# Group-normalised shifted-window mixing followed by convolved multi-head linear attention

A Trainium2 kernel in raw Bass, and a series of changes to it. Each change is traced through the code, then its result is given.

The kernel runs as phases; `window_mixing`, `projections`, `convolved_heads` and `output` are printed, each with one instruction block per engine and intermediate results kept in DRAM scratch. In `window_mixing`, PE transposes padded windows into `t_ps`, ACT copies them to `xT`, PE mixes them head by head into `m_ps`, and transposes the result back into `k_ps` while DVE drains both and prepares the next image's group norm through `stat_ps`. In `convolved_heads`, each of 128 steps takes `raw` data that ACT copies into a high part `dh`, from which a subtraction makes the low part `dl`, and PE convolves them into `c_ps`. Semaphores do the ordering between engines: a "full" count tells a reader that a buffer is written, and a "taken" count tells the writer that it has been read. In `over_image_pairs` and `over_head_pairs` the first and last loop bodies are unrolled and the middle ones run in a `Fori` loop.

## The inputs

The reference program's inputs, by name, type and shape:

~~~text
x: float32 [8, 256, 64, 64]
L0_conv_w: float32 [16, 64, 64]
L0_conv_b: float32 [16, 64]
L1_conv_w_qkv: float32 [768, 256]
L1_conv_w_dw: float32 [768, 1, 5, 5]
L1_conv_w_pw: float32 [768, 8, 1, 1]
L1_conv_w_proj: float32 [256, 512]
L1_conv_bn_gamma: float32 [256]
L1_conv_bn_beta: float32 [256]
L1_conv_bn_mean: float32 [256]
L1_conv_bn_var: float32 [256]
~~~

## The kernel

This version passes the check below. Parts that the changes do not touch are left out, as marked.

~~~python
from contextlib import ExitStack
import concourse.bass as bass
from concourse import mybir
F32 = mybir.dt.float32
F32R = mybir.dt.float32r
ALU = mybir.AluOpType
ACT = mybir.ActivationFunctionType
AX = mybir.AxisListType
P = 128
B, C, H, W = 8, 256, 64, 64
CT = C // P
GN_CH = 8
GN_EPS = 1e-5
WS, SHIFT, MIX_HEADS = 8, 4, 16
MIX_CH = C // MIX_HEADS
WIN_ROWS = (H + WS) // WS
PAIRS = (W + WS + 15) // 16
PAD_W = PAIRS * 16
WR = 3
GROUPS = WIN_ROWS // WR
GP = WR * PAIRS
FILLS = (GP + 1) // 2
D = 8
AH = 32
HT = P // D
QT = 6
NB = 16
PBK = NB + 1
PN = PBK * PBK
NPH = 16
POS = NB * NB
TAP = 8
BN_EPS = 1e-5
ATT_EPS = 1e-15
KT = 4
VW = P + 1
def at_least(eng, sem, value):
    if isinstance(value, int) and value <= 0:
        return
    eng.wait_ge(sem, value)
class Own:
    def __init__(self, eng, start):
        self.eng, self.start = eng, start
    def wait_ge(self, sem, value):
        if not isinstance(value, int):
            self.eng.wait_ge(self.start, 1)
        self.eng.wait_ge(sem, value)
def over_image_pairs(eng, body):
    body(0, False)
    with eng.Fori(1, B // 2 - 1) as i:
        body(i, False)
    body(B // 2 - 1, True)
class Chain:
    def __init__(self, eng, sem):
        self.eng, self.sem, self.base, self.n = eng, sem, 0, 0
    def __call__(self, ins):
        self.n += 1
        ins.then_inc(self.sem, 1)
        self.eng.wait_ge(self.sem, self.base + self.n)
def norm_moments(dve, bst, x, pieces):
    for ct, k in pieces:
        last = dve.bn_stats(bst[:, ct, k, :], x[:, ct, 512 * k:512 * k + 512])
    return last
def norm_scale(dve, chain, b, T, mv, bst, stat_ps, sem):
    def moments():
        for ct in range(CT):
# ... lines 67 to 74 left out
    def variance():
        dve.wait_ge(sem["group_sum"], 2 * b + 2)
        dve.tensor_scalar(T["ve"][:, :], stat_ps[:, 2:4], GN_EPS, None, ALU.add).then_inc(sem["var"], 1)
    def scale():
        dve.wait_ge(sem["std"], b + 1)
# ... lines 80 to 88 left out
NORM_CHAIN = 7
CONST_STEPS = 7 + NPH
def norm_group_sums(pe, b, T, mv, stat_ps, gavg, sem):
    def means():
        pe.wait_ge(sem["moments"], 2 * b + 1)
        pe.matmul(stat_ps[:, 0:2], gavg[:, :], mv[:, :, 0], start=True, stop=True).then_inc(sem["group_sum"], 1)
    def variances():
        pe.wait_ge(sem["moments"], 2 * b + 2)
        pe.matmul(stat_ps[:, 2:4], gavg[:, :], T["vc"][:, :], start=True, stop=True).then_inc(sem["group_sum"], 1)
    return means, variances
def norm_std(act, b, T, sem):
    act.wait_ge(sem["var"], b + 1)
    act.activation(T["std"][:, :], T["ve"][:, :], ACT.Sqrt).then_inc(sem["std"], 1)
def norm_tiles(sb, sem_of, tag):
    T = {n: sb(f"{tag}_{n}", [P, CT], F32) for n in
# ... lines 104 to 106 left out
def make_constants(nc, ctx, two_phases, K):
    def sb(name, shape, dt=F32):
        return ctx.enter_context(nc.sbuf_tensor(name, shape, dt))
# ... lines 110 to 114 left out
    K["x_stored"] = [[ctx.enter_context(nc.semaphore(f"x_stored{i}_{g}")) for g in range(GROUPS)] for i in range(2)]
    K["taps_out"] = ctx.enter_context(nc.semaphore("taps_out"))
    K["taps_sorted"] = ctx.enter_context(nc.semaphore("taps_sorted"))
# ... lines 118 to 120 left out
    K["pw_loaded"], K["bn_loaded"] = (ctx.enter_context(nc.semaphore(n)) for n in ("pw_loaded", "bn_loaded"))
    K["qkv_stored"] = [ctx.enter_context(nc.semaphore(f"qkv_stored{i}")) for i in range(4)]
    K["wq_loaded"] = ctx.enter_context(nc.semaphore("wq_loaded"))
    K["p_mv"] = sb("pmv", [P, CT, 2])
    K["p_norm"] = norm_tiles(sb, lambda name: ctx.enter_context(nc.semaphore(name)), "p")
    K["images"] = [two_phases.enter_context(nc.sbuf_tensor(f"image{i}", [P, CT, H * W], F32)) for i in range(2)]
    K["w_qkv"] = two_phases.enter_context(nc.sbuf_tensor("wq_raw", [P, QT, C], F32))
    done = K["const_done"] = ctx.enter_context(nc.semaphore("const_done"))
# ... lines 129 to 151 left out
def window_mixing(nc, K, x_in, w_mix, b_mix, w_qkv, w_dw, x1_dram, taps_dram):
    with ExitStack() as ctx:
        def sb(name, shape, dt=F32):
            return ctx.enter_context(nc.sbuf_tensor(name, shape, dt))
        def psum(name, shape):
            return ctx.enter_context(nc.psum_tensor(name, shape, F32))
        def sem(name):
            return ctx.enter_context(nc.semaphore(name))
# ... lines 160 to 168 left out
        dw = sb("dw", [P, QT, 25])
        flip = sb("flip", [P, 25])
        shifted = sb("shifted", [P, NPH, TAP * TAP])
        side = sb("side", [P, 2])
        bias = sb("mix_bias", [P, MIX_HEADS])
        bst = sb("mbst", [P, CT, 8, 6])
        mv = sb("mmv", [P, CT, 2])
        T, ns = norm_tiles(sb, sem, "m")
        def norm_of(b):
            if isinstance(b, int) and b == B:
                return 0, K["p_norm"][0], K["p_mv"], K["p_norm"][1]
            return b, T, mv, ns
        t_ps = psum("t_ps", [P, 3, 512])
        m_ps = psum("m_ps", [P, 2, 512])
        k_ps = psum("k_ps", [P, 3, 512])
        stat_ps = t_ps[:, 2, 0:4]
        w_loaded, w_zero, b_loaded, b_ready = sem("w_loaded"), sem("w_zero"), sem("b_loaded"), sem("b_ready")
        b_turned = sem("b_turned")
        w_turned, w_ready = sem("w_turned"), sem("w_ready")
        pad_zero = sem("pad_zero")
        dw_loaded, dw_laid, taps_out = sem("dw_loaded"), sem("dw_laid"), K["taps_out"]
        LOAD_ROWS = ((0, 16), (16, 40), (40, 64))
        STORE_ROWS = ((0, 20), (20, 44), (44, 64))
        x_loaded = [[sem(f"x_loaded{i}_{g}") for g in range(GROUPS)] for i in range(2)]
        x_stored = K["x_stored"]
        t_full, t_taken = sem("t_full"), sem("t_taken")
        m_full, m_taken = sem("m_full"), sem("m_taken")
        k_full, k_taken = sem("k_full"), sem("k_taken")
        xn_ready = sem("xn_ready")
        counted = sem("m_counted")
        N_T, N_M, N_K = GROUPS * FILLS, GROUPS * MIX_HEADS // 2, 3 * WIN_ROWS
        def load_matrices(eng, w):
            for r in range(WS):
                p0 = 16 * r + 8 * w
                eng.dma_start(w_in[p0:p0 + 8, :, :], w_mix[:, 8 * r:8 * r + 8, :].rearrange("h i j -> i h j"))\
                    .then_inc(w_loaded, 16)
        block = ctx.enter_context(nc.Block())
        @block.sync
        def _(sp):
            load_matrices(sp, 0)
            sp.dma_start(b_raw[:, :], b_mix[:, :]).then_inc(b_loaded, 16)
            for t in range(QT):
                src = w_qkv.rearrange("(h k c) i -> k h c i", k=3, c=D)[t // 2, HT * (t % 2):HT * (t % 2) + HT, :, :]
                sp.dma_start(K["w_qkv"][:, t, :], src).then_inc(K["wq_loaded"], 16)
                rows = w_dw.rearrange("(h k c) i y x -> k h c (i y x)", k=3, c=D)[t // 2, HT * (t % 2):HT * (t % 2) + HT, :, :]
                sp.dma_start(dw[:, t, :], rows).then_inc(dw_loaded, 16)
            def body(i, last):
                for par in range(2):
                    b = 2 * i + par
                    for g in range(GROUPS):
                        y0, y1 = STORE_ROWS[g]
                        sp.wait_ge(k_taken, N_K * b + 3 * WR * (g + 1))
                        sp.dma_start(x1_dram[b, :, W * y0:W * y1].rearrange("(t p) n -> p t n", p=P),
                                     x[par][:, :, W * y0:W * y1]).then_inc(x_stored[par][g], 16)
# ... lines 223 to 255 left out
            def body(i, last):
                for par in range(2):
                    load(2 * i + par, i, par)
# ... lines 259 to 261 left out
        def _(act):
            load_matrices(act, 1)
            act.wait_ge(b_loaded, 16)
            act.activation(b_wide[:, :].rearrange("h (r w c) -> h r w c", w=2, c=8),
                           b_raw[:, :].rearrange("h (r c) -> h r c", c=8).unsqueeze(2).broadcast_to([MIX_HEADS, WS, 2, WS]),
                           ACT.Copy).then_inc(b_ready, 1)
            act.wait_ge(b_turned, 1)
            act.activation(bias[:, :], k_ps[:, 0, 0:MIX_HEADS], ACT.Copy).then_inc(b_ready, 1)
            for f in range(MIX_HEADS // 4):
                act.wait_ge(w_turned, f + 1)
                act.activation(wT[:, 4 * f:4 * f + 4, :].rearrange("p h m -> p (h m)"), (t_ps, m_ps)[f // 2][:, f % 2, :],
                               ACT.Copy).then_inc(w_ready, 1)
            def normalise(b, par):
                act.wait_ge(ns["scale"], b + 1)
# ... lines 276 to 286 left out
                act.wait_ge(xn_ready, b + 1)
                act.activation(T["used"][:, 0:1], T["sc"][:, 0:1], ACT.Copy).then_inc(ns["scaled"], 1)
            norm_std(act, 0, T, ns)
            act.wait_ge(pad_zero, 1)
            normalise(0, 0)
            def body(i, last_body):
                for par in range(2):
                    b = 2 * i + par
                    for g in range(GROUPS):
                        at_least(act, m_full, N_M * b + (MIX_HEADS // 2) * (g - 1))
                        for f in range(FILLS):
                            n = FILLS * g + f
                            np_ = min(2, GP - 2 * f)
                            act.wait_ge(t_full, N_T * b + n + 1)
                            act.activation(xT[:, (g + par) % 2, 2 * f:2 * f + np_, :].rearrange("p a c -> p (a c)"),
                                           t_ps[:, n % 3, 0:np_ * C], ACT.Copy).then_inc(t_taken, 1)
                    image, Tn, _, nsn = norm_of(b + 1)
                    norm_std(act, image, Tn, nsn)
                    if not (last_body and par == 1):
                        normalise(b + 1, 1 - par)
            over_image_pairs(act, body)
        @block.tensor
        def _(pe):
            pe.wait_ge(b_ready, 1)
            pe.wait_ge(K["const_done"], CONST_STEPS)
            pe.transpose(k_ps[:, 0, 0:MIX_HEADS], b_wide[:, :], K["ident"][0:MIX_HEADS, 0:MIX_HEADS]).then_inc(b_turned, 1)
            pe.wait_ge(w_zero, 3)
            for f in range(MIX_HEADS // 4):
                for j in range(4):
                    last = pe.transpose((t_ps, m_ps)[f // 2][:, f % 2, P * j:P * j + P], w_raw[:, 4 * f + j, :],
                                        K["ident"][:, :])
                last.then_inc(w_turned, 1)
            for link in norm_group_sums(pe, 0, T, mv, stat_ps, K["gavg"], ns):
                link()
            pe.wait_ge(w_ready, MIX_HEADS // 4)
            def turn(b, g):
                for f in range(FILLS):
                    n = FILLS * g + f
                    at_least(pe, t_taken, N_T * b + n - 2)
                    for a in range(2 * f, min(2 * f + 2, GP)):
                        wy, q = WR * g + a // PAIRS, a % PAIRS
                        for ct in range(CT):
                            o = (a - 2 * f) * C + ct * P
                            last = pe.transpose(t_ps[:, n % 3, o:o + P],
                                                xpad[:, ct, q, WS * wy:WS * wy + WS, :].rearrange("p r c -> p (r c)"), K["ident"][:, :])
                    last.then_inc(t_full, 1)
            def mix(b, g, par, between={}):
                for hp in range(MIX_HEADS // 2):
                    if hp in between:
                        between[hp]()
                    n = (MIX_HEADS // 2) * g + hp
                    if hp == 0:
                        pe.wait_ge(t_taken, N_T * b + FILLS * (g + 1))
                    at_least(pe, m_taken, N_M * b + n - 1)
                    for j in range(2):
                        h = 2 * hp + j
                        last = pe.matmul(m_ps[:, n % 2, j * GP * MIX_CH:(j + 1) * GP * MIX_CH], wT[:, h, :],
                                         xT[:, (g + par) % 2, :, MIX_CH * h:MIX_CH * h + MIX_CH],
                                         start=True, stop=True)
                    last.then_inc(m_full, 1)
            def turn_back(b, g, par, r):
                wy = WR * g + r
                pe.wait_ge(m_taken, N_M * b + (MIX_HEADS // 2) * (g + 1))
                for u in range(3):
                    at_least(pe, k_taken, N_K * b + 3 * wy + u - 2)
                    for q, ct in ([(q, u) for q in range(4)] if u < CT else [(4, 0), (4, 1)]):
                        o = P * q if u < CT else P * ct
                        last = pe.transpose(k_ps[:, u, o:o + P], yT[:, (g + par) % 2, PAIRS * r + q, P * ct:P * ct + P],
                                            K["ident"][:, :])
                    last.then_inc(k_full, 1)
            def body(i, last_body):
                for par in range(2):
                    b = 2 * i + par
                    pe.wait_ge(xn_ready, b + 1)
                    turn(b, 0)
                    turn(b, 1)
                    mix(b, 0, par)
                    turn(b, 2)
                    rows = {3 + 2 * r: (lambda r=r: turn_back(b, 0, par, r)) for r in range(WR)}
                    image, Tn, mvn, nsn = norm_of(b + 1)
                    means, variances = norm_group_sums(pe, image, Tn, mvn, stat_ps, K["gavg"], nsn)
                    def means_after_pairs():
                        pe.wait_ge(t_taken, N_T * (b + 1))
                        means()
                    rows.update({2: means_after_pairs, 4: variances})
                    mix(b, 1, par, rows)
                    mix(b, 2, par, {2 + 2 * r: (lambda r=r: turn_back(b, 1, par, r)) for r in range(WR)})
                    for r in range(WR):
                        turn_back(b, 2, par, r)
            over_image_pairs(pe, body)
        @block.vector
        def _(dve):
            chain = Chain(dve, ns["chain"])
            PIECES = [[(ct, k) for ct in range(CT) for k in range(W * y0 // 512, W * y1 // 512)] for y0, y1 in LOAD_ROWS]
            def moments(b, par, i, g, parts=None):
                if (parts is None or parts[0] == 0) and not (isinstance(b, int) and b == B):
                    dve.wait_ge(x_loaded[par][g], 16 * (i + 1))
# ... lines 384 to 439 left out
            def body(i, last_body):
                for par in range(2):
                    b = 2 * i + par
                    npar, ni = (1, i) if par == 0 else (0, i + 1)
                    moments(b + 1, npar, ni, 0)
                    add_bias(b, 0, par, {2 + k: (lambda k=k: moments(b + 1, npar, ni, 1, [k])) for k in range(6)})
                    moments(b + 1, npar, ni, 2)
                    image, Tn, mvn, nsn = norm_of(b + 1)
                    start, centre, variance, scale = norm_scale(dve, Chain(dve, nsn["chain"]), image, Tn, mvn, bst, stat_ps, nsn)
                    start()
                    between = {2: centre, 4: variance, 6: scale}
                    between.update({3 + 2 * r: (lambda r=r: add_row(b, 0, par, r)) for r in range(WR)})
                    add_bias(b, 1, par, between)
                    add_bias(b, 2, par, {2 + 2 * r: (lambda r=r: add_row(b, 1, par, r)) for r in range(WR)})
                    for r in range(WR):
                        add_row(b, 2, par, r)
            over_image_pairs(dve, body)
def projections(nc, K, x1_dram, qkv_dram, w_pw, bn_in, taps_dram, sorted_dram):
    with ExitStack() as ctx:
        def sb(name, shape, dt=F32):
            return ctx.enter_context(nc.sbuf_tensor(name, shape, dt))
        def psum(name, shape):
            return ctx.enter_context(nc.psum_tensor(name, shape, F32))
        def sem(name):
            return ctx.enter_context(nc.semaphore(name))
        NCH = 8
        TILES = (2, 4, 3, 5, 0, 1)
# ... lines 467 to 499 left out
        def place(n):
            return 2 * (n // 4) + n % 2
# ... lines 502 to 514 left out
        def _(sp):
            for t in range(QT):
                rows = w_pw.rearrange("(h k o) c y x -> k h o (c y x)", k=3, o=D)[t // 2, HT * (t % 2):HT * (t % 2) + HT, :, :]
                sp.dma_start(K["pw_raw"][:, t, :], rows).then_inc(K["pw_loaded"], 16)
            with nc.allow_non_contiguous_dma(reason="256 values each"):
                for n, v in bn_in.items():
                    sp.dma_start(K["bn"][n][:, :], v.rearrange("(t p) -> p t", p=P)).then_inc(K["bn_loaded"], 16)
            sp.wait_ge(K["taps_out"], 16 * QT)
            for p in range(NPH):
                src = taps_dram.rearrange("t (h c) p n -> p c (t h) n", c=D)[p, :, :, :]
                sp.dma_start(sorted_dram[D * p:D * p + D, :, :], src).then_inc(K["taps_sorted"], 16)
            for par in range(2):
                for g in range(GROUPS):
                    sp.wait_ge(K["x_stored"][par][g], 16 * (B // 2))
            own = Own(sp, w_loaded)
            def body(i, last):
                for par in range(2):
                    b = 2 * i + par
                    for n in range(NCH):
                        c = place(n)
                        p0 = 4 * ((n // 2 + 2) % 4) + 2 * ((n + 1) % 2)
                        own.wait_ge(staged, NCH * b + n + 1)
                        for t in (2, 4, 3, 5):
                            sp.dma_start(qkv_dram[P * t:P * t + P, p0:p0 + 2, image(i, par), :], stage[:, c, t, :, :])\
                                .then_inc(stored[c], 16)
                        own.wait_ge(q_ready, NCH * b + n + 1)
                        own.wait_ge(q_ready_v, NCH * b + n + 1)
                        for t in (0, 1):
                            sp.dma_start(qkv_dram[P * t:P * t + P, p0:p0 + 2, image(i, par), :], stage[:, c, t, :, :])\
                                .then_inc(stored[c], 16)
            over_image_pairs(sp, body)
        def stage_free(eng, b, n):
            at_least(eng, stored[place(n)], 16 * QT * (2 * b + uses(n)))
        @block.gpsimd
# ... lines 549 to 552 left out
            def body(i, last_body):
                for par in range(2):
                    b = 2 * i + par
                    for n in range(NCH):
                        pool.wait_ge(kv_ready, 2 * (NCH * b + n + 1))
                        pool.wait_ge(kv_ready_v, 2 * (NCH * b + n + 1))
                        stage_free(pool, b, n)
                        pool.tensor_tensor(tick[:, n % 4:n % 4 + 1], K["ident"][:, 0:1], K["ident"][:, 1:2], ALU.add)
                        for j, t in enumerate((2, 4, 3, 5)):
                            last = pool.tensor_copy(inside(t, n), dense(kv[:, n % 2, j, :]))
                        last.then_inc(staged, 1)
            over_image_pairs(pool, body)
        @block.scalar
        def _(act):
            for f in range(3):
                act.wait_ge(w_turned, f + 1)
                act.activation(wh[:, :, P * 2 * f:P * 2 * f + 2 * P], t_ps[:, f % 2, :].rearrange("p (c m) -> p c m", c=CT),
                               ACT.Copy).then_inc(w_split, 1)
                act.wait_ge(w_split, 2 * f + 2)
            def split(b, n, par):
                if n == 0:
                    act.wait_ge(ns["scale"], b + 1)
# ... lines 575 to 582 left out
                if n == NCH - 1:
                    act.activation(T["used"][:, 0:1], T["nb"][:, 0:1], ACT.Copy).then_inc(ns["scaled"], 1)
                at_least(act, o_full, QT * (NCH * b + n - 1))
                act.activation(xh[:, n % 2, :, :], xn[:, n % 2, :, :], ACT.Copy).then_inc(xh_ready, 1)
            def body(i, last_body):
                for par in range(2):
                    b = 2 * i + par
                    split(b, 0, par)
                    for n in range(NCH):
# ... lines 592 to 594 left out
                        def key(u):
                            act.wait_ge(o_full, o0 + 2 * u + 1)
                            if u == 0:
                                at_least(act, staged, NCH * b + n - 1)
                                at_least(act, t_full, 4 * (NCH * b + n - 1))
                            act.activation(kv[:, n % 2, 2 * u, :], o_ps[:, (2 * u) % 3, :], ACT.Copy).then_inc(kv_ready, 1)
                        def turned(u):
                            act.wait_ge(t_full, 4 * (NCH * b + n) + 2 * u + 1)
# ... lines 603 to 611 left out
                        stage_free(act, b, n)
                        act.activation(inside(0, n), dense(o_ps[:, 1, :]), ACT.Copy).then_inc(q_ready, 1)
                        turned(1)
                        if n == 6 and not (last_body and par == 1):
# ... lines 616 to 677 left out
            def body(i, last_body):
                for par in range(2):
                    b = 2 * i + par
                    for n in range(NCH):
                        pe.wait_ge(xh_ready, NCH * b + n + 1)
                        pe.wait_ge(xl_ready, NCH * b + n + 1)
                        for j in range(3):
                            product(b, n, j)
                        turn(b, n, 0)
                        product(b, n, 3)
                        sum_vk(b, n, 0)
                        product(b, n, 4)
                        turn(b, n, 1)
                        product(b, n, 5)
                        sum_vk(b, n, 1)
                        if n == 6 and not (last_body and par == 1):
                            for link in norm_group_sums(pe, b + 1, T, mv, stat_ps, K["gavg"], ns):
                                link()
            over_image_pairs(pe, body)
        @block.vector
        def _(dve):
            chain = Chain(dve, ns["chain"])
            for f in range(3):
                dve.wait_ge(w_split, 2 * f + 1)
                hi = wh[:, :, P * 2 * f:P * 2 * f + 2 * P]
                dve.tensor_tensor(wl[:, :, P * 2 * f:P * 2 * f + 2 * P], t_ps[:, f % 2, :].rearrange("p (c m) -> p c m", c=CT),
                                  hi.bitcast(F32), ALU.subtract).then_inc(w_split, 1)
            def moments(b, par, i, quarter):
                if quarter == 0:
# ... lines 707 to 716 left out
            dve.wait_ge(zeroed, 3)
            def split(b, n):
                dve.wait_ge(xh_ready, NCH * b + n + 1)
                dve.tensor_tensor(xl[:, n % 2, :, :], xn[:, n % 2, :, :], xh[:, n % 2, :, :].bitcast(F32),
                                  ALU.subtract).then_inc(xl_ready, 1)
            def body(i, last_body):
                for par in range(2):
# ... lines 724 to 758 left out
            over_image_pairs(dve, body)
def over_head_pairs(eng, body):
    body(0, False)
    with eng.Fori(1, AH // 2 - 1) as i:
        body(i, False)
    body(AH // 2 - 1, True)
def convolved_heads(nc, K, w_proj, sorted_dram, qkv_dram, yq_dram):
    with ExitStack() as ctx:
        def sb(name, shape, dt=F32):
            return ctx.enter_context(nc.sbuf_tensor(name, shape, dt))
        def psum(name, shape):
            return ctx.enter_context(nc.psum_tensor(name, shape, F32))
        def sem(name):
            return ctx.enter_context(nc.semaphore(name))
        STEPS = B // 2
        TT = TAP * TAP
# ... lines 775 to 793 left out
        sums = sb("sums", [P, AH, B, D + 1])
        c_ps = psum("c_ps", [P, 2, 512])
        kt_ps, vt_ps = psum("kt_ps", [P, 512]), psum("vt_ps", [P, 512])
        vk_ps = psum("yvk_ps", [P, 512])
        s_ps = psum("s_ps", [P, 2, 512])
        pw_loaded, taps_loaded = K["pw_loaded"], [sem(f"taps_loaded{i}") for i in range(2)]
        pr_loaded, std_in, std_out, bn_link = sem("pr_loaded"), sem("bn_var"), sem("bn_std"), sem("bn_chain")
        pr_scaled, pr_turned, pr_ready = sem("pr_scaled"), sem("pr_turned"), sem("pr_ready")
        init, turned, pw_ready = sem("init"), sem("pw_turned"), sem("pw_ready")
        raw_loaded = [sem(f"raw_loaded{i}") for i in range(2)]
        hi_ready, lo_ready = sem("hi_ready"), sem("lo_ready")
        w_prod, w_hi, w_lo = sem("w_prod"), sem("w_hi"), sem("w_lo")
        c_full, q_out, k_out, v_out = sem("c_full"), sem("q_out"), sem("k_out"), sem("v_out")
        kt_full, vt_full = sem("kt_full"), sem("vt_full")
        k_taken, v_taken = sem("yk_taken"), sem("yv_taken")
        vk_full, diag_ready = sem("yvk_full"), sem("diag_ready")
        summed, s_full, s_taken = sem("summed"), sem("s_full"), sem("s_taken")
        stored = [sem(f"yq_stored{i}") for i in range(2)]
        qkv_v = qkv_dram.rearrange("(k h c) p b n -> k h p c (b n)", k=3, c=D)
        yq_v = yq_dram.rearrange("(h d) p b n -> h p d (b n)", d=D)
        block = ctx.enter_context(nc.Block())
        def load_taps(eng, half):
            eng.dma_start(taps[:, :, :].rearrange("p (k a h) n -> p k a (h n)", k=3, a=2)[:, :, half, :],
                          sorted_dram.rearrange("p (k a h) n -> p k a (h n)", k=3, a=2)[:, :, half, :])\
                .then_inc(taps_loaded[half], 16)
        def steps_of(i):
            for hp in range(2):
                for j in range(STEPS):
                    yield hp, 2 * i + hp, j, 2 * STEPS * i + STEPS * hp + j
        @block.sync
        def _(sp):
            own = Own(sp, pr_loaded)
            sp.wait_ge(K["taps_sorted"], 16 * NPH)
            load_taps(sp, 0)
            for c in range(4):
                sp.wait_ge(K["qkv_stored"][c], 16 * QT * 2 * B)
            def store(h, j, s):
                own.wait_ge(q_out, s + 1)
                sp.dma_start(yq_v[h, :, :, 2 * POS * j:2 * POS * j + 2 * POS], qy[:, j % 2, :]).then_inc(stored[j % 2], 16)
            def body(i, last):
                for hp, h, j, s in steps_of(i):
                    if not isinstance(s, int) or s >= 2:
                        own.wait_ge(hi_ready, s - 1)
                        own.wait_ge(lo_ready, s - 1)
                    for k in range(3):
                        sp.dma_start(raw[j % 2][:, k, :], qkv_v[k, h, :, :, 2 * PN * j:2 * PN * j + 2 * PN])\
                            .then_inc(raw_loaded[j % 2], 16)
                    if not isinstance(s, int) or s >= 3:
                        store(h if j == STEPS - 1 else h - 1, (j + 1) % STEPS, s - 3)
# ... lines 843 to 847 left out
        @block.gpsimd
        def _(pool):
            pool.dma_start(pr_raw[:, :, :], w_proj.rearrange("(t p) k -> p t k", p=P)).then_inc(pr_loaded, 16)
            def weights_low(h, par):
                pool.wait_ge(w_hi, h + 1)
                at_least(pool, c_full, 3 * STEPS * (h - 1))
                pool.tensor_tensor(wl[par][:, :, :], wprod[:, :, :, :].rearrange("p k a o -> p k (a o)"),
                                   wh[par][:, :, :].bitcast(F32), ALU.subtract).then_inc(w_lo, 1)
            def split(s, j):
                pool.wait_ge(hi_ready, s + 1)
                pool.tensor_tensor(dl[j % 2][:, :, :], raw[j % 2][:, :, :], dh[j % 2][:, :, :].bitcast(F32), ALU.subtract)\
                    .then_inc(lo_ready, 1)
            pool.wait_ge(raw_loaded[0], 48)
            load_taps(pool, 1)
            weights_low(0, 0)
            pool.wait_ge(lo_ready, 1)
            def body(i, last):
                for hp, h, j, s in steps_of(i):
                    end = last and hp == 1
                    if not (end and j == STEPS - 1):
                        split(s + 1, j + 1)
                    if j == 2 and not end:
                        weights_low(h + 1, 1 - hp)
            over_head_pairs(pool, body)
        @block.scalar
        def _(act):
            act.wait_ge(pw_loaded, 16 * QT)
            act.activation(pw_rep[:, :, :, :], pw_raw[:, :, :].unsqueeze(2).broadcast_to([P, QT, NPH, D]), ACT.Copy)\
                .then_inc(pw_ready, 1)
            act.wait_ge(turned, 1)
            act.activation(pw[:, 0:4 * HT, :].rearrange("p g o -> p (g o)"), c_ps[:, 0, :], ACT.Copy).then_inc(pw_ready, 1)
            act.activation(pw[:, 4 * HT:6 * HT, :].rearrange("p g o -> p (g o)"), c_ps[:, 1, 0:2 * P], ACT.Copy)\
                .then_inc(pw_ready, 1)
            act.wait_ge(std_in, 1)
            act.activation(bn["std"][:, :], bn["ve"][:, :], ACT.Sqrt).then_inc(std_out, 1)
            act.wait_ge(pr_turned, 1)
            act.activation(K["projT"][:, :, :].rearrange("p k c -> p (k c)"), s_ps[:, :, :].rearrange("p a n -> p (a n)"),
                           ACT.Copy).then_inc(pr_ready, 1)
            act.wait_ge(pr_turned, 2)
            act.activation(K["spread"][:, :, :].rearrange("p t c -> p (t c)"), kt_ps[:, :], ACT.Copy).then_inc(pr_ready, 1)
            def weights_high(h, par):
                act.wait_ge(w_prod, h + 1)
                at_least(act, c_full, 3 * STEPS * (h - 1))
                act.activation(wh[par][:, :, :], wprod[:, :, :, :].rearrange("p k a o -> p k (a o)"), ACT.Copy)\
                    .then_inc(w_hi, 1)
            def split(s, j, use):
                act.wait_ge(raw_loaded[j % 2], 48 * use)
                at_least(act, c_full, 3 * (s - 1))
                act.activation(dh[j % 2][:, :, :], raw[j % 2][:, :, :], ACT.Copy).then_inc(hi_ready, 1)
            split(0, 0, 1)
            weights_high(0, 0)
            def body(i, last):
                for hp, h, j, s in steps_of(i):
                    end = last and hp == 1
                    if not (end and j == STEPS - 1):
                        split(s + 1, j + 1, 4 * i + 2 * hp + (j + 1) // 2 + 1)
                    act.wait_ge(c_full, 3 * s + 1)
                    at_least(act, stored[j % 2], 16 * (4 * i + 2 * hp + j // 2))
                    act.activation(qy[:, j % 2, :], c_ps[:, j % 2, :], ACT.Relu).then_inc(q_out, 1)
                    if j == 2 and not end:
                        weights_high(h + 1, 1 - hp)
                    act.wait_ge(c_full, 3 * s + 2)
                    at_least(act, kt_full, s)
                    act.activation(ky[:, :], c_ps[:, (j + 1) % 2, :], ACT.Relu).then_inc(k_out, 1)
                    act.wait_ge(kt_full, s + 1)
                    at_least(act, vk_full, s)
                    act.activation(kT[:, :, :].rearrange("p a c -> p (a c)"), kt_ps[:, :], ACT.Copy).then_inc(k_taken, 1)
            over_head_pairs(act, body)
        @block.tensor
        def _(pe):
# ... lines 918 to 935 left out
            def convolve(s, j, par, kind):
                if kind == 0:
                    pe.wait_ge(lo_ready, s + 1)
                if kind == 0:
                    at_least(pe, k_out, s)
# ... lines 941 to 954 left out
            def turn(s, src, ps, ready, taken, full):
                pe.wait_ge(ready, s + 1)
                at_least(pe, taken, s)
                for a in range(4):
                    last = pe.transpose(ps[:, P * a:P * a + P], src[:, P * a:P * a + P], K["ident"][:, :])
                last.then_inc(full, 1)
# ... lines 961 to 970 left out
            def body(i, last):
                for hp, h, j, s in steps_of(i):
                    prev = not isinstance(s, int) or s >= 1
                    if j == 0:
                        pe.wait_ge(w_lo, h + 1)
                    convolve(s, j, hp, 0)
                    if prev:
                        turn(s - 1, vy, vt_ps, v_out, v_taken, vt_full)
                    convolve(s, j, hp, 1)
                    if prev:
                        sum_vk(s - 1)
                    convolve(s, j, hp, 2)
                    turn(s, ky, kt_ps, k_out, k_taken, kt_full)
# ... lines 984 to 994 left out
        def _(dve):
# ... lines 996 to 1020 left out
            dve.wait_ge(pw_ready, 3)
            dve.wait_ge(taps_loaded[0], 16)
            def weights(h):
                at_least(dve, w_lo, h)
                at_least(dve, w_hi, h)
                tv = taps[:, :, :].rearrange("p (k h) n -> p k h n", k=3)[:, :, bass.ds(h, 1), :]
                pv = pw[:, :, :].rearrange("p (k h) o -> p k h o", k=3)[:, :, bass.ds(h, 1), :]
                tv = tv.rearrange("p k a n -> p k (a n)").unsqueeze(3).broadcast_to([P, 3, TT, D])
                pv = pv.broadcast_to([P, 3, TT, D])
                dve.tensor_tensor(wprod[:, :, :, :], tv, pv, ALU.mult).then_inc(w_prod, 1)
# ... lines 1031 to 1033 left out
                dve.tensor_copy(vT[:, :, 0:P], vt_ps[:, :].rearrange("p (a c) -> p a c", a=4)).then_inc(v_taken, 1)
            def keep_diagonal(h, j, s):
                at = sums[:, bass.ds(h, 1), 2 * j:2 * j + 2, :]
                prod = vk_ps[:, 0:2 * VW].rearrange("p (b n) -> p b n", b=2)
                dve.wait_ge(vk_full, s + 1)
                dve.tensor_tensor(diag[:, :, :], prod[:, :, 0:P], K["gmask"][:, :].unsqueeze(1).broadcast_to([P, 2, P]),
                                  ALU.mult).then_inc(diag_ready, 1)
                dve.tensor_copy(at[:, :, :, D:D + 1], prod[:, :, P:VW].unsqueeze(1)).then_inc(diag_ready, 1)
                dve.wait_ge(diag_ready, 2 * s + 1)
                dve.tensor_reduce(at[:, :, :, 0:D], diag[:, :, :].rearrange("p b (a d) -> p b d a", d=D).unsqueeze(1),
                                  AX.X, ALU.add).then_inc(summed, 1)
            weights(0)
            dve.wait_ge(hi_ready, 1)
            dve.tensor_tensor(dl[0][:, :, :], raw[0][:, :, :], dh[0][:, :, :].bitcast(F32), ALU.subtract).then_inc(lo_ready, 1)
            dve.wait_ge(taps_loaded[1], 16)
            def body(i, last):
                for hp, h, j, s in steps_of(i):
                    end = last and hp == 1
                    if not isinstance(s, int) or s >= 1:
                        turned(s - 1)
                        keep_diagonal(h if j else h - 1, (j - 1) % STEPS, s - 1)
                    if j == 1 and not end:
                        weights(h + 1)
                    dve.wait_ge(c_full, 3 * s + 3)
                    at_least(dve, vt_full, s)
                    dve.tensor_copy(vy[:, :], c_ps[:, j % 2, :]).then_inc(v_out, 1)
# ... lines 1060 to 1073 left out
def output(nc, K, x1_dram, qkv_dram, yq_dram, out_dram):
    with ExitStack() as ctx:
        def sb(name, shape, dt=F32):
            return ctx.enter_context(nc.sbuf_tensor(name, shape, dt))
        def psum(name, shape):
            return ctx.enter_context(nc.psum_tensor(name, shape, F32))
        def sem(name):
            return ctx.enter_context(nc.semaphore(name))
        UNITS, NCH = 4, 8
        HEADS = KT * HT
# ... lines 1084 to 1115 left out
        def units_of(i, last_body):
            for par in range(2):
                b = 2 * i + par
                for u in range(UNITS):
                    yield b, par, u, UNITS * b + u, not (last_body and par == 1)
        def load_q(eng, b, n):
            p0 = 4 * ((n // 2 + 2) % 4) + 2 * ((n + 1) % 2)
            for t in range(2):
# ... lines 1124 to 1133 left out
            def body(i, last_body):
                for par in range(2):
                    b = 2 * i + par
                    if isinstance(b, int) and b == 0:
                        load(1, 1)
                    elif not (last_body and par == 1):
                        own.wait_ge(x_stored[1 - par], 16 * (i + par))
                        load(b + 1, 1 - par)
                    own.wait_ge(z_taken, 2 * NCH * (b + 1))
                    sp.dma_start(out_dram[b, :, :].rearrange("(t p) n -> p t n", p=P), x1[par][:, :, :])\
                        .then_inc(x_stored[par], 16)
# ... lines 1145 to 1175 left out
            def body(i, last_body):
                for b, par, u, g, nxt in units_of(i, last_body):
                    r = 2 * (u % 2)
                    next_y(b, 2 * u, 2 * g, nxt)
                    next_q(b, u, 0, g, nxt)
                    low(2 * g + 1, r + 1)
                    next_q(b, u, 1, g, nxt)
                    next_y(b, 2 * u + 1, 2 * g + 1, nxt)
                    if nxt or u < UNITS - 1:
                        low(2 * g + 2, 2 - r)
            over_image_pairs(pool, body)
        @block.scalar
        def _(act):
# ... lines 1189 to 1203 left out
            def rec_high(g, r):
                act.wait_ge(rec_ready, 2 * g + 2)
                at_least(act, bc_full, 4 * (g - 1))
                act.activation(rh[:, r, :], rec[:, :], ACT.Copy).then_inc(rh_ready, 1)
            def vk_out(b):
                act.wait_ge(vk_turned, b + 1)
                act.activation(vkT[:, :, :].rearrange("p t c -> p (t c)"), f_ps[:, :], ACT.Copy).then_inc(vkT_ready, 1)
            def fold_high(b, par, half):
                act.wait_ge(f_full, 2 * b + half + 1)
# ... lines 1213 to 1233 left out
            def body(i, last_body):
                for b, par, u, g, nxt in units_of(i, last_body):
                    r = 2 * (u % 2)
                    more = nxt or u < UNITS - 1
                    def shift_next(p0):
                        if u >= 2 and nxt:
                            for piece in (p0, p0 + 1):
                                shift(b + 1, 1 - par, i + par + 1, 4 * (u - 2) + piece)
                    def relu_next(c):
                        if nxt or u < UNITS - 2:
                            relu((u + 2) % UNITS, c, r + c, 2 * (2 * i + par) + u // 2 + 2, 2 * g + c)
                    high(2 * g + 1, r + 1, 0)
                    high(2 * g + 1, r + 1, 1)
                    if nxt and u == 1:
                        vk_out(b + 1)
                    if nxt and u >= 2:
                        fold_high(b + 1, 1 - par, u - 2)
                    shift_next(0)
                    if more:
                        rec_high(g + 1, (u + 1) % 2)
                        relu_next(0)
                        high(2 * g + 2, 2 - r, 0)
                        relu_next(1)
                        high(2 * g + 2, 2 - r, 1)
                        shift_next(2)
# ... lines 1259 to 1352 left out
        def _(dve):
# ... lines 1354 to 1368 left out
            def fold_low(b, par, half):
                dve.wait_ge(fh_ready, 2 * b + half + 1)
                dve.tensor_tensor(fl[par][:, 2 * half:2 * half + 2, :].rearrange("p t c -> p (t c)"), f_ps[:, :],
                                  fh[par][:, 2 * half:2 * half + 2, :].rearrange("p t c -> p (t c)").bitcast(F32),
                                  ALU.subtract).then_inc(fl_ready, 1)
            def reciprocals(g, half):
                if half == 0:
# ... lines 1376 to 1381 left out
            def rec_low(g, r):
                dve.wait_ge(rh_ready, g + 1)
                dve.tensor_tensor(rl[:, r, :], rec[:, :], rh[:, r, :].bitcast(F32), ALU.subtract).then_inc(rl_ready, 1)
            def scale(k, r, half):
                dve.wait_ge(bc_full, 2 * k + half + 1)
# ... lines 1387 to 1434 left out
def build(nc, a, out, scratch):
    with ExitStack() as ctx:
        K = {}
# ... lines 1438 to 1445 left out
        K["projT"] = ctx.enter_context(nc.sbuf_tensor("projT", [P, KT, C], F32))
        K["spread"] = ctx.enter_context(nc.sbuf_tensor("spread", [P, KT, P], F32R))
        convolved_heads(nc, K, a["L1_conv_w_proj"], scratch["taps_sorted"], scratch["qkv"], scratch["yq"])
        output(nc, K, scratch["x1"], scratch["qkv"], scratch["yq"], out.rearrange("b c h w -> b c (h w)"))
_INS = ["x", "L0_conv_w", "L0_conv_b", "L1_conv_w_qkv", "L1_conv_w_dw", "L1_conv_w_pw", "L1_conv_w_proj",
        "L1_conv_bn_gamma", "L1_conv_bn_beta", "L1_conv_bn_mean", "L1_conv_bn_var"]
def kernel(**inputs):
# ... lines 1453 to 1457 left out
    for name in _INS:
        arr = np.ascontiguousarray(inputs[name])
        arrays[f"in_{name}"] = arr
        aps[name] = nc.dram_tensor(f"in_{name}", arr.shape, mybir.dt.from_np(arr.dtype), kind="ExternalInput").ap()
    out = nc.dram_tensor("out_0", (B, C, H, W), F32, kind="ExternalOutput").ap()
    scratch = {
        "x1": nc.dram_tensor("x1_scratch", (B, C, H * W), F32, kind="Internal").ap(),
        "qkv": nc.dram_tensor("qkv_scratch", (3 * C, NPH, B, PN), F32, kind="Internal").ap(),
        "yq": nc.dram_tensor("yq_scratch", (C, NPH, B, POS), F32, kind="Internal").ap(),
        "taps_sorted": nc.dram_tensor("tap_sorted", (P, QT * HT, TAP * TAP), F32, kind="Internal").ap(),
        "taps": nc.dram_tensor("tap_scratch", (QT, P, NPH, TAP * TAP), F32, kind="Internal").ap(),
# ... lines 1469 to 1473 left out
~~~

## The check

Each version is built for the chip and then run in the instruction-level simulator with its race detector on. The run must end, and the outputs must be finite and agree with the reference within bounds. A version can fail by a data race (a PSUM bank conflict among them), a semaphore race, a deadlock, NaN or inf, wrong values, a read of memory that it has not written, or a refusal by the build. The simulator fills memory that was never written with NaN and refuses most reads of bytes that still belong to an earlier tile.

## Change 1, to the kernel above

~~~diff
--- before.py
+++ after.py
@@ -178,10 +178,10 @@
             if isinstance(b, int) and b == B:
                 return 0, K["p_norm"][0], K["p_mv"], K["p_norm"][1]
             return b, T, mv, ns
-        t_ps = psum("t_ps", [P, 3, 512])
+        t_ps = psum("t_ps", [P, 2, 512])
         m_ps = psum("m_ps", [P, 2, 512])
         k_ps = psum("k_ps", [P, 3, 512])
-        stat_ps = t_ps[:, 2, 0:4]
+        stat_ps = psum("mstat_ps", [P, 4])
         w_loaded, w_zero, b_loaded, b_ready = sem("w_loaded"), sem("w_zero"), sem("b_loaded"), sem("b_ready")
         b_turned = sem("b_turned")
         w_turned, w_ready = sem("w_turned"), sem("w_ready")
@@ -299,7 +299,7 @@
                             np_ = min(2, GP - 2 * f)
                             act.wait_ge(t_full, N_T * b + n + 1)
                             act.activation(xT[:, (g + par) % 2, 2 * f:2 * f + np_, :].rearrange("p a c -> p (a c)"),
-                                           t_ps[:, n % 3, 0:np_ * C], ACT.Copy).then_inc(t_taken, 1)
+                                           t_ps[:, n % 2, 0:np_ * C], ACT.Copy).then_inc(t_taken, 1)
                     image, Tn, _, nsn = norm_of(b + 1)
                     norm_std(act, image, Tn, nsn)
                     if not (last_body and par == 1):
@@ -322,12 +322,12 @@
             def turn(b, g):
                 for f in range(FILLS):
                     n = FILLS * g + f
-                    at_least(pe, t_taken, N_T * b + n - 2)
+                    at_least(pe, t_taken, N_T * b + n - 1)
                     for a in range(2 * f, min(2 * f + 2, GP)):
                         wy, q = WR * g + a // PAIRS, a % PAIRS
                         for ct in range(CT):
                             o = (a - 2 * f) * C + ct * P
-                            last = pe.transpose(t_ps[:, n % 3, o:o + P],
+                            last = pe.transpose(t_ps[:, n % 2, o:o + P],
                                                 xpad[:, ct, q, WS * wy:WS * wy + WS, :].rearrange("p r c -> p (r c)"), K["ident"][:, :])
                     last.then_inc(t_full, 1)
             def mix(b, g, par, between={}):
@@ -365,10 +365,7 @@
                     rows = {3 + 2 * r: (lambda r=r: turn_back(b, 0, par, r)) for r in range(WR)}
                     image, Tn, mvn, nsn = norm_of(b + 1)
                     means, variances = norm_group_sums(pe, image, Tn, mvn, stat_ps, K["gavg"], nsn)
-                    def means_after_pairs():
-                        pe.wait_ge(t_taken, N_T * (b + 1))
-                        means()
-                    rows.update({2: means_after_pairs, 4: variances})
+                    rows.update({2: means, 4: variances})
                     mix(b, 1, par, rows)
                     mix(b, 2, par, {2 + 2 * r: (lambda r=r: turn_back(b, 1, par, r)) for r in range(WR)})
                     for r in range(WR):
@@ -824,7 +821,10 @@
         def _(sp):
             own = Own(sp, pr_loaded)
             sp.wait_ge(K["taps_sorted"], 16 * NPH)
-            load_taps(sp, 0)
+            for half in range(2):
+                sp.dma_start(taps[:, :, :].rearrange("p (k a h) n -> p k a (h n)", k=3, a=2)[:, :, half, :],
+                             sorted_dram.rearrange("p (k a h) n -> p k a (h n)", k=3, a=2)[:, :, half, :])\
+                    .then_inc(taps_loaded[half], 16)
             for c in range(4):
                 sp.wait_ge(K["qkv_stored"][c], 16 * QT * 2 * B)
             def store(h, j, s):
@@ -857,10 +857,8 @@
                 pool.wait_ge(hi_ready, s + 1)
                 pool.tensor_tensor(dl[j % 2][:, :, :], raw[j % 2][:, :, :], dh[j % 2][:, :, :].bitcast(F32), ALU.subtract)\
                     .then_inc(lo_ready, 1)
-            pool.wait_ge(raw_loaded[0], 48)
-            load_taps(pool, 1)
+            split(0, 0)
             weights_low(0, 0)
-            pool.wait_ge(lo_ready, 1)
             def body(i, last):
                 for hp, h, j, s in steps_of(i):
                     end = last and hp == 1
@@ -1043,8 +1041,6 @@
                 dve.tensor_reduce(at[:, :, :, 0:D], diag[:, :, :].rearrange("p b (a d) -> p b d a", d=D).unsqueeze(1),
                                   AX.X, ALU.add).then_inc(summed, 1)
             weights(0)
-            dve.wait_ge(hi_ready, 1)
-            dve.tensor_tensor(dl[0][:, :, :], raw[0][:, :, :], dh[0][:, :, :].bitcast(F32), ALU.subtract).then_inc(lo_ready, 1)
             dve.wait_ge(taps_loaded[1], 16)
             def body(i, last):
                 for hp, h, j, s in steps_of(i):
~~~

The change cuts `t_ps` to two banks, gives `stat_ps` its own PSUM tensor without the `t_taken` wait before `means`, issues both tap loads from SP, and moves the first `dl[0]` subtraction from DVE to Pool. Two things are to be checked: whether `turn` refills bank `n % 2` only after fill `n - 2` is copied out, and whether `lo_ready` still counts one increment per step.

`turn` writes fill `n` into `t_ps[:, n % 2, o:o + P]` after `at_least(pe, t_taken, N_T * b + n - 1)`. ACT raises `t_taken` once per copy, in order, so that count covers fills 0 to `n - 2` of this image. Fill 2 waits for 1, the copy of fill 0 from bank 0. `N_T` is 24, so parity carries over: fill 0 of image 1 waits for 23, the copy of fill 22. ACT reads the same `n % 2` after `t_full` reaches `N_T * b + n + 1`. `t_ps`, `m_ps` and `k_ps` fill 2 + 2 + 3 banks, which leaves `stat_ps` the eighth; `means` needs only `moments`, which DVE raises after its reads for the image before.

`lo_ready` is now raised by Pool alone: `split(0, 0)` gives count 1, and the loop calls `split(s + 1, j + 1)` at every step but the last, 127 more for 32 × 4 = 128 steps. Pool needs no wait on `raw_loaded[0]`, because ACT raises `hi_ready` only after 48 there. SP raises each `taps_loaded[half]` by the 16 that DVE awaits.

Verdict: it passes the check.

Result: the version passed the check.

## Change 2, on top of change 1

This one passes the check and is taken as given; a later change starts from it.

~~~diff
--- before.py
+++ after.py
@@ -809,10 +809,6 @@
         qkv_v = qkv_dram.rearrange("(k h c) p b n -> k h p c (b n)", k=3, c=D)
         yq_v = yq_dram.rearrange("(h d) p b n -> h p d (b n)", d=D)
         block = ctx.enter_context(nc.Block())
-        def load_taps(eng, half):
-            eng.dma_start(taps[:, :, :].rearrange("p (k a h) n -> p k a (h n)", k=3, a=2)[:, :, half, :],
-                          sorted_dram.rearrange("p (k a h) n -> p k a (h n)", k=3, a=2)[:, :, half, :])\
-                .then_inc(taps_loaded[half], 16)
         def steps_of(i):
             for hp in range(2):
                 for j in range(STEPS):
~~~

## Change 3, on top of change 2

~~~diff
--- before.py
+++ after.py
@@ -1037,6 +1037,8 @@
                 dve.tensor_reduce(at[:, :, :, 0:D], diag[:, :, :].rearrange("p b (a d) -> p b d a", d=D).unsqueeze(1),
                                   AX.X, ALU.add).then_inc(summed, 1)
             weights(0)
+            dve.wait_ge(hi_ready, 1)
+            dve.tensor_tensor(dl[0][:, :, :], raw[0][:, :, :], dh[0][:, :, :].bitcast(F32), ALU.subtract).then_inc(lo_ready, 1)
             dve.wait_ge(taps_loaded[1], 16)
             def body(i, last):
                 for hp, h, j, s in steps_of(i):
~~~

The change adds, on DVE after `weights(0)`, a wait on `hi_ready` and a subtraction into `dl[0]` that increments `lo_ready`, beside Pool's `split(0, 0)`. Two things are to be checked: whether the writes of `dl[0]` by DVE and Pool are ordered against each other and against PE's reads, and whether `lo_ready` reaching `s + 1` still means that step `s` is split.

Pool's first subtraction is `split(0, 0)`, which waits for `hi_ready` at 1 and writes `dl[0]`. The added DVE code also waits for `hi_ready` at 1 and writes the whole of `dl[0]`. ACT's single increment releases both. Neither engine waits for the other's `lo_ready`, so the two writes of `dl[0]` have no order between them. PE's `convolve` for step 0 waits for `lo_ready` at 1, which whichever write finishes first supplies, so PE can read while DVE is still writing.

`lo_ready` now gets 1 + 127 counts from Pool and one from DVE, 129 for 128 steps. Once both step 0 writes are done it has reached 2, the value on which PE starts step 1, although Pool need not have written `dl[1]`. SP is misled too: before reloading `raw[1]` for step 3 it waits for 2, and Pool may still be subtracting from the old contents.

The two writers of `dl[0]` compute the same difference, but the surplus count could spoil results on a chip. The double write is met first because it belongs to step 0.

Verdict: it fails with a data race.

Result: the version failed with a data race.

~~~text
RaceCondition: Single-core race (core 0)
WRITE(dl0) without proper synchronization with prior op WRITE(dl0) which is DVE instruction #1463, but this WRITE is only synchronized with DVE instructions through #1461.
Prior Instruction I-15446 : DVE TensorTensor wait:S[hi_ready]>=1 out=[dt.float32r@dl0_set:[[1734, 128], [1, 1734]]] in=[dt.float32@raw0_set:[[1734, 128], [1, 1734]], dt.float32@dh0_set:[[1734, 128], [1, 1734]]] op=AluOpType.subtract  update:S[lo_ready]++1
Current Instruction I-13372 :  PL TensorTensor wait:S[hi_ready]>=1 out=[dt.float32r@dl0_set:[[1734, 128], [1, 1734]]] in=[dt.float32@raw0_set:[[1734, 128], [1, 1734]], dt.float32@dh0_set:[[1734, 128], [1, 1734]]] op=AluOpType.subtract  update:S[lo_ready]++1
~~~

## Change 4, to the kernel above

~~~diff
--- before.py
+++ after.py
@@ -824,7 +824,10 @@
         def _(sp):
             own = Own(sp, pr_loaded)
             sp.wait_ge(K["taps_sorted"], 16 * NPH)
-            load_taps(sp, 0)
+            for half in range(2):
+                sp.dma_start(taps[:, :, :].rearrange("p (k a h) n -> p k a (h n)", k=3, a=2)[:, :, half, :],
+                             sorted_dram.rearrange("p (k a h) n -> p k a (h n)", k=3, a=2)[:, :, half, :])\
+                    .then_inc(taps_loaded[half], 16)
             for c in range(4):
                 sp.wait_ge(K["qkv_stored"][c], 16 * QT * 2 * B)
             def store(h, j, s):
@@ -857,10 +860,8 @@
                 pool.wait_ge(hi_ready, s + 1)
                 pool.tensor_tensor(dl[j % 2][:, :, :], raw[j % 2][:, :, :], dh[j % 2][:, :, :].bitcast(F32), ALU.subtract)\
                     .then_inc(lo_ready, 1)
-            pool.wait_ge(raw_loaded[0], 48)
-            load_taps(pool, 1)
+            split(0, 0)
             weights_low(0, 0)
-            pool.wait_ge(lo_ready, 1)
             def body(i, last):
                 for hp, h, j, s in steps_of(i):
                     end = last and hp == 1
@@ -1043,8 +1044,6 @@
                 dve.tensor_reduce(at[:, :, :, 0:D], diag[:, :, :].rearrange("p b (a d) -> p b d a", d=D).unsqueeze(1),
                                   AX.X, ALU.add).then_inc(summed, 1)
             weights(0)
-            dve.wait_ge(hi_ready, 1)
-            dve.tensor_tensor(dl[0][:, :, :], raw[0][:, :, :], dh[0][:, :, :].bitcast(F32), ALU.subtract).then_inc(lo_ready, 1)
             dve.wait_ge(taps_loaded[1], 16)
             def body(i, last):
                 for hp, h, j, s in steps_of(i):
~~~

The change issues both halves of the tap load from SP and moves the first subtraction into `dl[0]` from DVE to Pool as `split(0, 0)`, dropping Pool's waits on `raw_loaded[0]` and `lo_ready`. Two things are to be checked: whether `lo_ready` still rises exactly once per step, in step order, and whether each half of `taps` has landed before `weights` reads it.

On Pool, `split(0, 0)` raises `lo_ready` to 1, and the loop calls `split(s + 1, j + 1)` at each of the 32 × 4 = 128 steps except the last, 127 more. DVE's subtraction is gone, so one in-order queue raises the semaphore and a count of `s + 1` means steps 0 to `s` are split. `split(0, 0)` waits for `hi_ready` at 1, which ACT raises after `raw_loaded` at 48, so `raw[0]` has landed without a wait of Pool's own. `weights_low(0, 0)` behind it needs `w_hi`; ACT issues `split(0, 0, 1)` ahead of `weights_high(0, 0)`, so the queues do not wait on each other.

SP waits for `taps_sorted` at 16 × 16 = 256 and then issues one DMA per half, each adding 16 to its own `taps_loaded[half]`. In `(k a h)` the 32 heads split into 0 to 15 and 16 to 31. `weights(0)` reads head 0 after `taps_loaded[0]` reaches 16, and `weights(h + 1)` runs only in the loop, behind `dve.wait_ge(taps_loaded[1], 16)`. The Trainium skill's DMA page states that the full 16 means all data has landed.

Verdict: it passes the check.

Result: the version passed the check.
